# Selective state-space block, linear attention, retrieved experts and gated feed-forward network

A Trainium2 kernel in Tile, and a series of changes to it. Each change is traced through the code, then its result is given.

The kernel treats 4 x 1024 tokens as eight groups of 512. `first_group` prepares group 0; the loop over `NG * N` = 128 steps then runs two halves `q` each, in which Scalar forms `decay`, Pool forms `times_b`, Vector runs `tensor_tensor_scan` and TensorE serves `sum_up`. Beside the scan, `tick` advances the generators in `prep` (next group), `ends` (finish and norm) and `mlps`, one stage at a time. The `Pinned` wrappers keep the instructions issued through them on each engine in the order of the code, while tags with few slots and generated semaphores order writers and readers of SBUF and PSUM tiles. The attention, expert and feed-forward stages follow with pools of their own.

## The inputs

The reference program's inputs, by name, type and shape:

~~~text
L0_attn_a_resid: float32 [4, 1024, 256]
L0_attn_a_norm_w: float32 [256]
L0_attn_a_skip_w: float32 [512, 256]
L0_attn_a_in_w: float32 [512, 256]
L0_attn_a_conv_w: float32 [512, 4]
L0_attn_a_conv_b: float32 [512]
L0_attn_a_wd1: float32 [128, 512]
L0_attn_a_wd2: float32 [512, 128]
L0_attn_a_wd2_b: float32 [512]
L0_attn_a_wB: float32 [16, 512]
L0_attn_a_wC: float32 [16, 512]
L0_attn_a_A_log: float32 [512, 16]
L0_attn_a_W_D: float32 [512]
L0_attn_a_out_w: float32 [256, 512]
L0_attn_b_Wq: float32 [256, 256]
L0_attn_b_Wk: float32 [256, 256]
L0_attn_b_Wv: float32 [256, 256]
L0_attn_b_Wu: float32 [256, 256]
L0_attn_b_Wo: float32 [256, 256]
L0_ffn_W_q: float32 [256, 128]
L0_ffn_keys: float32 [2, 64, 64]
L0_ffn_down_embed: float32 [512, 256]
L0_ffn_up_embed: float32 [512, 256]
L0_ffn_gate_w: float32 [256, 1024]
L0_ffn_up_w: float32 [256, 1024]
L0_ffn_down_w: float32 [1024, 256]
~~~

## The kernel

This version passes the check below. Parts that the changes do not touch are left out, as marked.

~~~python
from contextlib import ExitStack
from types import SimpleNamespace
import numpy as np
import concourse.bacc as bacc
import concourse.bass as bass
import concourse.tile as tile
from concourse import mybir
from concourse.bass_utils import run_bass_kernel_spmd
from concourse.masks import make_identity
F32 = mybir.dt.float32
AF = mybir.ActivationFunctionType
ALU = mybir.AluOpType
AX = mybir.AxisListType
PSUM = bass.MemoryType.PSUM
DRAM = bass.MemoryType.DRAM
P = 128
B, L, D = 4, 1024, 256
NT = B * L
KD = D // P
G = 512
NG = NT // G
TG = G // P
E, N, R, KC = 512, 16, 128, 4
EC = E // P
NEXP, NKEY, TOPK, INTER = 512, 64, 8, 1024
XC = NEXP // P
IC = INTER // P
HEADS, DH = 16, 16
EPS = 1e-5
class Pinned:
    def __init__(self, tc, eng):
        self.tc, self.eng = tc, eng
    def __getattr__(self, name):
        f = getattr(self.eng, name)
        def call(*args, **kw):
            return self.tc.keep_in_program_order(f(*args, **kw))
        return call
class Net:
    def __init__(self, ctx, tc, io):
        self.tc, self.nc, self.io = tc, tc.nc, io
        nc = self.nc
        self.const = ctx.enter_context(tc.tile_pool(name="const", bufs=1))
        self.small = ctx.enter_context(tc.tile_pool(name="small", bufs=4))
        self.ident = self.const.tile([P, P], F32, tag="ident", name="ident")
        make_identity(nc, self.ident)
        self.eps = self.const.tile([P, 1], F32, tag="eps", name="eps")
        nc.vector.memset(self.eps, EPS)
        self.mhalf = self.const.tile([P, 1], F32, tag="mhalf", name="mhalf")
        nc.vector.memset(self.mhalf, -0.5)
    def load(self, pool, name, shape, src=None, eng=None):
        t = pool.tile(shape, F32, tag=f"w_{name}", name=f"w_{name}")
        (eng or self.nc.scalar).dma_start(out=t, in_=self.io[name] if src is None else src)
        return t
    def load_rows(self, pool, name, k, m, eng=None):
        src = self.io[name].rearrange("(k p) m -> p k m", p=P)
        return self.load(pool, name, [P, k, m], src, eng)
    def layernorm(self, g, out):
        nc, xg = self.nc, self.x[g]
        st = self.small.tile([P, TG, 6], F32, tag="bnst", name="bnst")
        mv = self.small.tile([P, TG, 2], F32, tag="bnmv", name="bnmv")
# ... lines 61 to 63 left out
        ri = self.small.tile([P, TG], F32, tag="ri", name="ri")
# ... lines 65 to 71 left out
    def transposed(self, pool, src, k):
        ps = pool.tile([P, G], F32, tag="mm", name="tr")
        for t in range(TG):
            self.nc.tensor.transpose(
                ps[:, t * P : (t + 1) * P], src[:, t, k * P : (k + 1) * P], self.ident
            )
        return ps
    def product(self, pool, pairs, m=P, n=G, tag="mm"):
        ps = pool.tile([m, n], F32, tag=tag, name="ps")
        for i, (lhsT, rhs) in enumerate(pairs):
            self.nc.tensor.matmul(
                ps, lhsT=lhsT, rhs=rhs, start=i == 0, stop=i == len(pairs) - 1
            )
        return ps
    def ssm(self, xs, hs, behind):
        nc, tc, io = self.nc, self.tc, self.io
        act, dve = Pinned(tc, nc.scalar), Pinned(tc, nc.vector)
        pool, pe, sp = Pinned(tc, nc.gpsimd), Pinned(tc, nc.tensor), Pinned(tc, nc.sync)
        xv = io["x"].rearrange("(g t p) d -> g p t d", p=P, t=TG)
        with ExitStack() as ctx:
            dram = ctx.enter_context(tc.tile_pool(name="ssm_dram", bufs=2, space=DRAM))
            late = ctx.enter_context(tc.tile_pool(name="ssm_late", bufs=1, side="right"))
            late2 = ctx.enter_context(tc.tile_pool(name="ssm_late2", bufs=2, side="right"))
            late3 = ctx.enter_context(tc.tile_pool(name="ssm_late3", bufs=3, side="right"))
            late4 = ctx.enter_context(tc.tile_pool(name="ssm_late4", bufs=4, side="right"))
            mm = ctx.enter_context(
                tc.tile_pool(name="ssm_mm", bufs=3, space=PSUM, side="right")
            )
            scan = ctx.enter_context(ExitStack())
            wp = scan.enter_context(tc.tile_pool(name="ssm_w", bufs=1))
            one = scan.enter_context(tc.tile_pool(name="ssm_one", bufs=1))
            two = scan.enter_context(tc.tile_pool(name="ssm_two", bufs=2))
            hp = scan.enter_context(tc.tile_pool(name="ssm_h", bufs=2, space=PSUM))
            ap = scan.enter_context(tc.tile_pool(name="ssm_a", bufs=3, space=PSUM))
            xw, gates, norms, bcds = {}, {}, {}, {}
            ended, gated_all, stored = {-2, -1}, {-2, -1}, set()
            def load_x(g):
                xw[g] = late4.tile([P, TG, D], F32, tag="x", name="xw")
                if g:
                    sp.dma_start(out=xw[g], in_=xv[g])
                else:
                    for t in range(TG):
                        sp.dma_start(out=xw[g][:, t, :], in_=xv[g][:, t, :])
            def weights(name):
                t = one.tile([P, KD, E], F32, tag="w4", name=name)
                sp.dma_start(out=t, in_=io[name].rearrange("(k p) m -> p k m", p=P))
                return t
            load_x(0)
            in_w0 = weights("in_wT")
            skip_w0 = late.tile([P, IC, G], F32, tag="av", name="skip_w0")[:, :KD, :]
            sp.dma_start(out=skip_w0, in_=io["skip_wT"].rearrange("(k p) m -> p k m", p=P))
            load_x(1)
            conv_w = self.load(wp, "conv_w", [P, EC, KC])
# ... lines 125 to 130 left out
            a_log = self.load(wp, "A_log", [P, EC, N])
            w_d_col = self.load(wp, "W_D", [P, EC])
            out_w = self.load_rows(late, "out_wT", EC, D)
            down_w = self.load_rows(late, "down_w", IC, D)
            a_neg = wp.tile([P, EC, N], F32, tag="a_neg", name="a_neg")
            state = wp.tile([P, EC, N], F32, tag="state", name="state")
            carry = wp.tile([P, EC, KC - 1], F32, tag="carry", name="carry")
            def rsqrt(out, v):
                pool.tensor_scalar(out, v, EPS, None, ALU.add)
                pool.tensor_tensor(out, out, self.mhalf.to_broadcast(list(out.shape)), ALU.pow)
            def moments(g):
                mv = late2.tile([P, TG, 2], F32, tag="mv", name="mv")
                for t in range(TG):
                    st = late2.tile([P, 6], F32, tag="st", name="st")
                    dve.bn_stats(st, xw[g][:, t, :])
                    dve.bn_aggr(mv[:, t, :], st)
                return mv
            def shift(s, mean, name):
                b = late2.tile([P, TG], F32, tag=name, name=name)
                pool.tensor_tensor(b, mean, s, ALU.mult)
                pool.tensor_scalar(b, b, -1.0, None, ALU.mult)
                return b
            def statistics(g):
                mv = moments(g)
                mean, var = mv[:, :, 0], mv[:, :, 1]
                yield
                s1 = late4.tile([P, TG], F32, tag="s1", name="s1")
                s2 = late4.tile([P, TG], F32, tag="s2", name="s2")
                rsqrt(s1, var)
                yield
                pool.tensor_tensor(s2, s1, s1, ALU.mult)
                pool.tensor_tensor(s2, s2, var, ALU.mult)
                rsqrt(s2, s2)
                yield
                pool.tensor_tensor(s2, s2, s1, ALU.mult)
                b1, b2 = shift(s1, mean, f"b1{g % 2}"), shift(s2, mean, f"b2{g % 2}")
                pool.tensor_scalar(s1, s1, 1.0, None, ALU.add)
                norms[g] = s1, b1, s2, b2
                yield
            def mul(ps, pairs, first=True, last=True):
                for i, (lhsT, rhs) in enumerate(pairs):
                    pe.matmul(
                        ps, lhsT=lhsT, rhs=rhs, start=first and i == 0,
                        stop=last and i == len(pairs) - 1,
                    )
            def bank(shape, name):
                return mm.tile(shape, F32, tag="mm", name=name)
            def silu_gate(g):
                act.activation(gates[g], gates[g], AF.Silu)
            def turn(src, k):
                ps = bank([P, G], "tr")
                for t in range(TG):
                    pe.transpose(
                        ps[:, t * P : (t + 1) * P], src[:, t, k * P : (k + 1) * P], self.ident
                    )
                return ps
            def normalised(g, out, s, b, ts=range(TG)):
                for t in ts:
                    st, bt = s[:, t : t + 1], b[:, t : t + 1]
                    act.activation(
                        out[:, t, :], xw[g][:, t, :], AF.Identity, scale=st, bias=bt
                    )
            def evac(out, ps, scale=None, bias=None):
                if scale is not None:
                    act.activation(out, ps, AF.Copy, scale=scale)
                elif bias is not None:
                    act.activation(out, ps, AF.Identity, bias=bias)
                else:
                    act.copy(out, ps)
            def begun(xc, t):
                ps = bank([P, E], "xdT")
                for c in range(EC):
                    pe.transpose(
                        ps[:, c * P : (c + 1) * P], xc[:, c, t * P : (t + 1) * P], self.ident
                    )
                return ps
            def prepare(g, got):
# ... lines 208 to 210 left out
                rn = one.tile([P, TG, D], F32, tag="rn", name="rn")
# ... lines 212 to 215 left out
                rnT = one.tile([P, KD, G], F32, tag="rnT", name="rnT")
                evac(rnT[:, 0, :], ps, scale=norm_w[:, 0:1])
                ps = turn(rn, 1)
                xin = one.tile([P, EC, KC - 1 + G], F32, tag="xe", name="xin")
# ... lines 220 to 225 left out
                def w_in(c):
                    ps = bank([P, G], "xin")
                    mul(ps, [(in_w[:, k, c * P : (c + 1) * P], rnT[:, k, :]) for k in range(KD)])
                    return ps
                xc = one.tile([P, EC, G], F32, tag="xc", name="xc")
# ... lines 231 to 238 left out
                def tap():
                    c, k = begun_taps.pop(0)
                    part, by = xin[:, c, k : k + G], conv_w[:, c, k : k + 1]
                    t = two.tile([P, G], F32, tag="tap", name="tap")
                    act.activation(t, part, AF.Copy, scale=by)
                    pool.tensor_tensor(xc[:, c, :], xc[:, c, :], t, ALU.add)
# ... lines 245 to 264 left out
                gate = late2.tile([P, EC, G], F32, tag="gate", name="gate")
                def w_skip(c):
                    ps = bank([P, G], "skip")
                    cs = slice(c * P, (c + 1) * P)
                    mul(ps, [(skip_w[:, k, cs], rnT[:, k, :]) for k in range(KD)])
                    return ps
# ... lines 271 to 286 left out
                dt1 = one.tile([P, G], F32, tag="db", name="dt1")
# ... lines 288 to 290 left out
                def z(c):
                    ps = bank([P, G], "z")
                    mul(ps, [(wd2[:, c * P : (c + 1) * P], dt1)])
                    return ps
                delta = two.tile([P, EC, G], F32, tag="delta", name="delta")
                dx = two.tile([P, EC, G], F32, tag="dx", name="dx")
                def step_sizes(c, ps):
                    evac(delta[:, c, :], ps, bias=wd2_b[:, c : c + 1])
                def by_x(c):
                    pool.tensor_tensor(dx[:, c, :], delta[:, c, :], xc[:, c, :], ALU.mult)
                def by_w_d(c):
                    evac(xc[:, c, :], xc[:, c, :], scale=w_d_col[:, c : c + 1])
                yield 1.8, 0.6
                bc = one.tile([P, EC, KC - 1 + G], F32, tag="xe", name="bc")[: 2 * N, 0, :G]
                evac(bc, ps)
                bcd = dram.tile([N, G], F32, tag="bcd", name="bcd")
# ... lines 307 to 321 left out
                cT = late2.tile([P, TG, N], F32, tag="cT", name="cT")
# ... lines 323 to 332 left out
                acc = late2.tile([P, TG, E], F32, tag="acc", name="acc")
# ... lines 334 to 345 left out
            def finish(g, acc):
                gate, xg = gates[g], xw[g]
                def turned(t):
                    ps = bank([P, EC, P], "yT")
                    for c in range(EC):
                        pe.transpose(ps[:, c, :], acc[:, t, c * P : (c + 1) * P], self.ident)
                    return ps
                yield 0.5, 0
                ps = turned(0)
                for t in range(TG):
# ... lines 356 to 358 left out
                    y = late.tile([P, EC, P], F32, tag="y", name="y")
# ... lines 360 to 371 left out
            def ask_w():
                i = asked_w[0]
                if i < NG * 2 * IC:
                    name = "gate_w" if i // IC % 2 == 0 else "up_w"
                    w = late3.tile([P, KD, P], F32, tag="gu", name=name)
# ... lines 377 to 380 left out
            def norm(g, got):
                yield 0, 0, 0, True
                mv = moments(g)
                ri = late2.tile([P, TG], F32, tag="ri", name="ri")
# ... lines 385 to 390 left out
                if g < NG - 1:
                    ln = one.tile([P, TG, D], F32, tag="rn", name="ln")
                else:
                    ln = late4.tile([P, TG, D], F32, tag="x", name="ln")
# ... lines 395 to 398 left out
                hT = late2.tile([P, KD, G], F32, tag="hT", name="hT")
# ... lines 400 to 407 left out
            def mlp(g, hT):
                xg = xw[g]
                ups = {}
                def raised(c, ps):
                    while ups:
                        by_up(min(ups))
                    if room[0] >= 0.8:
                        ups[c] = late2.tile([P, G], F32, tag="up", name="up_v")
# ... lines 416 to 421 left out
                def by_up(c):
                    pool.tensor_tensor(av[:, c, :], av[:, c, :], ups.pop(c), ALU.mult)
                def silu(c, ps):
                    t = late2.tile([P, G], F32, tag="up", name="tanh")
                    act.activation(t, ps, AF.Tanh, scale=0.5)
                    dve.scalar_tensor_tensor(av[:, c, :], t, 1.0, ps, ALU.add, ALU.mult)
                yield 0, 0
                av = late.tile([P, IC, G], F32, tag="av", name="av")
# ... lines 430 to 472 left out
            class Queue:
                def __init__(self):
                    self.all, self.cost = [], None
                def add(self, it):
                    self.all.append(it)
                def next_cost(self):
                    while self.cost is None and self.all:
                        self.cost = next(self.all[0], None)
                        if self.cost is None:
                            self.all.pop(0)
                    return self.cost
                def stage(self):
                    if self.next_cost() is not None:
                        self.cost = next(self.all[0], None)
                        if self.cost is None:
                            self.all.pop(0)
                def fits(self, pe_us, act_us):
                    c = self.next_cost()
                    return c is not None and c[0] <= pe_us and c[1] <= act_us
            prep, ends, mlps = Queue(), Queue(), Queue()
            def end(g):
                yield from finish(g, data[g][3])
                got = []
                yield from norm(g, got)
                mlps.add(mlp(g, *got))
            LONG, RATE, MOST = 4.0, 3.2, 4.6
            left, free, room, since, waited = [0.0], [0.0], [0.0], [9], [0]
            def tick(ahead):
                left[0] = min(left[0] + RATE, MOST)
                free[0], lump = min(free[0] + 2.7, 4.0), False
                room[0] = min(room[0] + 1.3, 1.9)
                light = all((q.next_cost() or (0, 0))[0] < 1 for q in (prep, ends))
                held = False
                for q, must in ((prep, True), (ends, False), (mlps, False), (mlps, False)):
                    c = q.next_cost()
                    if c is None or q is mlps and held:
                        continue
                    long = c[1] > LONG
                    if long and not must:
                        after = prep.next_cost()
                        if lump or since[0] < 2 or after is not None and after[1] > LONG:
                            continue
                    if len(c) > 3 and not lump and waited[0] < 2:
                        waited[0] += 1
                        continue
                    fits = c[0] <= left[0] and (c[1] <= max(free[0], 0.6) or long and free[0] > 1.0)
                    fits = fits and (len(c) < 3 or c[2] <= room[0])
                    held = held or q is ends and (c[0] > left[0] or c[0] > 0.5 and since[0] < 0)
                    if must or fits:
                        if long:
                            ahead()
                            lump, since[0] = True, -1
                        if len(c) > 3:
                            waited[0] = 0
                        q.stage()
                        left[0] -= c[0]
                        free[0] -= c[1]
                        room[0] -= c[2] if len(c) > 2 else 0
                        after = mlps.next_cost()
                        if q is mlps and (not light or c == (0, 0) or after and after[1]):
                            break
                since[0] += 1
            data = {}
            def first_group():
                mhalf = self.mhalf.to_broadcast([P, TG])
                mv = moments(0)
                mean, var = mv[:, :, 0], mv[:, :, 1]
                s1, s2 = (late4.tile([P, TG], F32, tag=n, name=n) for n in ("s1", "s2"))
                b1, b2 = (late2.tile([P, TG], F32, tag=f"{n}0", name=n) for n in ("b1", "b2"))
                dve.tensor_scalar(s1, var, EPS, None, ALU.add)
                pool.tensor_tensor(s1, s1, mhalf, ALU.pow)
                dve.tensor_tensor(s2, s1, s1, ALU.mult)
                dve.tensor_tensor(s2, s2, var, ALU.mult)
                dve.tensor_scalar(s2, s2, EPS, None, ALU.add)
                pool.tensor_tensor(s2, s2, mhalf, ALU.pow)
                dve.tensor_tensor(s2, s2, s1, ALU.mult)
                dve.scalar_tensor_tensor(b2, mean, -1.0, s2, ALU.mult, ALU.mult)
                rn = one.tile([P, TG, D], F32, tag="rn", name="rn")
                turned = [bank([P, G], "tr") for _ in range(KD)]
                for t in range(TG):
                    st, bt = s2[:, t : t + 1], b2[:, t : t + 1]
                    dve.tensor_scalar(rn[:, t, :], xw[0][:, t, :], st, bt, ALU.mult, ALU.add)
                    for k in range(KD):
                        pe.transpose(
                            turned[k][:, t * P : (t + 1) * P], rn[:, t, k * P : (k + 1) * P],
                            self.ident,
                        )
                rnT = one.tile([P, KD, G], F32, tag="rnT", name="rnT")
                dve.tensor_scalar(rnT[:, 0, :], turned[0], norm_w[:, 0:1], None, ALU.mult)
                evac(rnT[:, 1, :], turned[1], scale=norm_w[:, 1:2])
                act.activation(a_neg, a_log, AF.Exp)
                act.activation(a_neg, a_neg, AF.Copy, scale=-1.0)
                xin = one.tile([P, EC, KC - 1 + G], F32, tag="xe", name="xin")
                pool.memset(xin[:, :, : KC - 1], 0.0)
                xc = one.tile([P, EC, G], F32, tag="xc", name="xc")
                gate = late2.tile([P, EC, G], F32, tag="gate", name="gate")
                def raise_by(ps, w, c):
                    cs = slice(c * P, (c + 1) * P)
                    mul(ps, [(w[:, k, cs], rnT[:, k, :]) for k in range(KD)])
                    return ps
                def w_in(c):
                    if c < 3:
                        ps = bank([P, G], "xin")
                    else:
                        ps = hp.tile([P, G], F32, tag="hT", name="xin")
                    return raise_by(ps, in_w0, c)
                def w_skip(c):
                    if c:
                        ps = ap.tile([P, G], F32, tag="a", name="skip")
                    else:
                        ps = hp.tile([P, G], F32, tag="hT", name="skip")
                    return raise_by(ps, skip_w0, c)
                def taken(c, ps):
                    act.copy(xin[:, c, KC - 1 :], ps)
                    act.activation(
                        xc[:, c, :], ps, AF.Identity, scale=conv_w[:, c, KC - 1 :],
                        bias=conv_b[:, c : c + 1],
                    )
                    for k in range(KC - 1):
                        dve.scalar_tensor_tensor(
                            xc[:, c, :], xin[:, c, k : k + G], conv_w[:, c, k : k + 1],
                            xc[:, c, :], ALU.mult, ALU.add,
                        )
                xins = [w_in(c) for c in range(EC)]
                skips = [w_skip(0), w_skip(1)]
                taken(0, xins[0])
                taken(1, xins[1])
                sums = []
                for c in range(EC):
                    act.activation(xc[:, c, :], xc[:, c, :], AF.Silu)
                    if c + 2 < EC:
                        taken(c + 2, xins[c + 2])
                        skips.append(w_skip(c + 2))
                    if c == 0:
                        sums = bank([P, G], "dt1"), bank([2 * N, G], "bc")
                    at = c == 0, c == EC - 1
                    mul(sums[0], [(wd1[:, c, :], xc[:, c, :])], *at)
                    mul(sums[1], [(wbc[:, c, :], xc[:, c, :])], *at)
                act.copy(carry, xin[:, :, G:])
                numbers = statistics(1)
                next(numbers)
                dt1 = one.tile([P, G], F32, tag="db", name="dt1")
                dve.tensor_copy(dt1, sums[0])
                bc = one.tile([P, EC, KC - 1 + G], F32, tag="xe", name="bc")[: 2 * N, 0, :G]
                act.copy(bc, sums[1])
                bcd = dram.tile([N, G], F32, tag="bcd", name="bcd")
                sp.dma_start(out=bcd, in_=bc[:N, :])
                bcds[0] = bcd
                delta = two.tile([P, EC, G], F32, tag="delta", name="delta")
                dx = two.tile([P, EC, G], F32, tag="dx", name="dx")
                bts[0] = thr.tile([P, G], F32, tag="bt", name="bt")
                for c in range(EC):
                    ps = bank([P, G], "z")
                    mul(ps, [(wd2[:, c * P : (c + 1) * P], dt1)])
                    act.activation(delta[:, c, :], ps, AF.Softplus, bias=wd2_b[:, c : c + 1])
                    if c == 1:
                        b0 = hp.tile([P, G], F32, tag="hT", name="b0")
                        mul(b0, [(ones, bc[:1, :])])
                act.copy(bts[0], b0)
                for c in range(EC):
                    dve.tensor_copy(gate[:, c, :], skips[c])
                for c in range(EC):
                    dve.tensor_tensor(dx[:, c, :], delta[:, c, :], xc[:, c, :], ALU.mult)
                u = four.tile([P, 2, G], F32, tag="u", name="u")
                for c in range(2):
                    dve.tensor_tensor(u[:, c, :], dx[:, c, :], b0, ALU.mult)
                us[0] = u
                ps = bank([P, TG, 2 * N], "bcT")
                for t in range(TG):
                    pe.transpose(
                        ps[:, t, :], bc[:, t * P : (t + 1) * P], self.ident[: 2 * N, : 2 * N]
                    )
                cT = late2.tile([P, TG, N], F32, tag="cT", name="cT")
                acc = late2.tile([P, TG, E], F32, tag="acc", name="acc")
                data[0] = delta, dx, cT, acc
                gates[0] = gate
                times_b(1)
                for c in range(EC):
                    pool.tensor_scalar(
                        xc[:, c, :], xc[:, c, :], w_d_col[:, c : c + 1], None, ALU.mult
                    )
                for k in range(3):
                    decay(k)
                evac(cT, ps[:, :, N:])
                for t in range(TG):
                    evac(acc[:, t, :], begun(xc, t))
                for _ in numbers:
                    pass
                pool.tensor_tensor(b1, mean, s1, ALU.mult)
                pool.tensor_scalar(b1, b1, -1.0, None, ALU.mult)
                pool.tensor_scalar(s1, s1, 1.0, None, ALU.add)
                def shifted():
                    for t in (0, 2):
                        yield 0, 1.0
                        normalised(0, xw[0], s1, b1, (t, t + 1))
                mlps.add(shifted())
            thr = scan.enter_context(tc.tile_pool(name="ssm_thr", bufs=2))
            four = scan.enter_context(tc.tile_pool(name="ssm_four", bufs=4))
            ones = two.tile([P, G], F32, tag="tap", name="ones")[:1, :P]
            pool.memset(ones, 1.0)
            engines = SimpleNamespace(tensor=pe, vector=dve, scalar=act, gpsimd=pool, sync=sp)
            first_h = {}
            us, bts, decays = {}, {}, {}
            def row(s):
                if s < NG * N:
                    n = s % N
                    bts[s] = thr.tile([P, G], F32, tag="bt", name="bt")
                    sp.dma_start(
                        out=bts[s], in_=bcds[s // N][n : n + 1, :].partition_broadcast(P)
                    )
            def times_b(q):
                g, n, half = q // (2 * N), q // 2 % N, q % 2
                if g >= NG:
                    return
                dx = data[g][1]
                if half == 0:
                    row(q // 2 + 1)
                u = four.tile([P, 2, G], F32, tag="u", name="u")
                pool.tensor_tensor(
                    u, dx[:, 2 * half : 2 * half + 2, :],
                    bts[q // 2].unsqueeze(1).to_broadcast([P, 2, G]), ALU.mult,
                )
                us[q] = u
            def decay(k, spare=False):
                s, c = k // EC, k % EC
                if k not in decays and s < NG * N:
                    a = (one if spare else ap).tile([P, G], F32, tag="a", name="a")
                    n = s % N
                    act.activation(
                        a, data[s // N][0][:, c, :], AF.Exp, scale=a_neg[:, c, n : n + 1]
                    )
                    decays[k] = a
            def sum_up(s, h, half):
                g, n = s // N, s % N
                cT, acc = data[g][2:]
                for t in (2 * half, 2 * half + 1):
                    ps = hp.tile([P, E], F32, tag="hT", name="hT")
# ... lines 710 to 716 left out
            AHEAD = 3
# ... lines 718 to 726 left out
            for s in range(NG * N):
# ... lines 728 to 732 left out
                if n == 0 and g + 1 < NG:
                    for _ in stats:
                        pass
                    while ends.next_cost():
                        ends.stage()
                    data[g + 1] = []
                    prep.add(prepare(g + 1, data[g + 1]))
                if g == NG - 1 and n == N // 2:
                    silu_gate(g)
                h = two.tile([P, EC, G], F32, tag="h", name="h")
                for half in range(2):
# ... lines 744 to 746 left out
                    for i in range(2):
                        decay(2 * q + i)
                    for i in range(2):
                        c = 2 * half + i
                        dve.tensor_tensor_scan(
                            h[:, c, :], decays.pop(2 * q + i), u[:, i, :],
                            0.0 if first else state[:, c, n : n + 1], ALU.mult, ALU.add,
                        )
                    if kept_state is not None:
# ... lines 756 to 761 left out
                    if q % (2 * N) >= 27 and g + 2 < NG and g + 2 not in counted:
                        while g + 2 not in xw:
                            mlps.stage()
                        counted.add(g + 2)
                        stats = statistics(g + 2)
                    if next(stats, 0) is None:
                        room[0] -= 1
                    tick(lambda: (decay(2 * q + 2), decay(2 * q + 3, True), decay(2 * q + 4)))
                if g == NG - 1 and n == N // 2 + 1:
                    while g - 1 not in ended:
                        ends.stage()
                    t = late2.tile([P, EC, G], F32, tag="gate", name="asked")
                    for i in range(2):
                        first_h[i * NG // 2] = t[:, i * KD : (i + 1) * KD, :]
                        sp.dma_start(out=first_h[i * NG // 2], in_=hs[i * NG // 2])
                    key_w = late2.tile([P, TG, E], F32, tag="acc", name="key_w")
                if g == NG - 1 and n == N - 4:
                    self.key_weights(engines, self.w, key_w, bank)
                if first:
                    def kept_state(n=n, h=h):
                        act.copy(state[:, :, n : n + 1], h[:, :, G - 1 : G])
                before = h
            route0 = bank([P, 2, 2, 2 * NKEY], "route")
            self.scores(engines, self.w, 0, first_h, route0)
            for half in range(2):
# ... lines 787 to 789 left out
            behind(
                SimpleNamespace(
                    engines=engines, ends=ends, mlps=mlps, bank=bank, stored=stored,
                    route0=route0, first_h=first_h, key_w=key_w,
                )
            )
    def attention(self):
        nc, tc = self.nc, self.tc
        with ExitStack() as ctx:
            wp = ctx.enter_context(tc.tile_pool(name="at_w", bufs=1, reuse_waits="tile"))
            two = ctx.enter_context(tc.tile_pool(name="at_two", bufs=2, reuse_waits="tile"))
            mm = ctx.enter_context(tc.tile_pool(name="at_mm", bufs=4, space=PSUM, reuse_waits="tile"))
            kvp = ctx.enter_context(tc.tile_pool(name="at_kv", bufs=1, space=PSUM, reuse_waits="tile"))
            op = ctx.enter_context(tc.tile_pool(name="at_o", bufs=2, space=PSUM, reuse_waits="tile"))
            wq = self.load_rows(wp, "Wq", KD, D)
            wkv = wp.tile([P, KD, 2 * D], F32, tag="wkv", name="wkv")
# ... lines 806 to 812 left out
            mask = wp.tile([P, P // DH, DH], F32, tag="mask", name="mask")
# ... lines 814 to 824 left out
            BT = L // P
            def batch(b):
                groups = (2 * b, 2 * b + 1)
                hT = two.tile([P, KD, L], F32, tag="hT", name="hT")
                for i, g in enumerate(groups):
                    ln = two.tile([P, TG, D], F32, tag="ln", name="ln")
# ... lines 831 to 834 left out
                kv = [
                    kvp.tile([P, P], F32, tag=f"kv{c}", name=f"kv{c}") for c in range(KD)
                ]
                u = two.tile([P, BT, D], F32, tag="u", name="u")
                for t in range(BT):
                    ts = slice(t * P, (t + 1) * P)
                    ps = self.product(mm, [(hT[:, k, ts], wkv[:, k, :]) for k in range(KD)])
                    kk = two.tile([P, D], F32, tag="kk", name="kk")
                    nc.scalar.activation(kk, ps[:, :D], AF.Relu, scale=scale)
                    vv = two.tile([P, D], F32, tag="vv", name="vv")
# ... lines 845 to 854 left out
                qT = two.tile([P, KD, L], F32, tag="qT", name="qT")
# ... lines 856 to 868 left out
                kvb = two.tile([P, KD, P], F32, tag="kvb", name="kvb")
                for c in range(KD):
                    nc.vector.tensor_tensor(kvb[:, c, :], kv[c], mask, ALU.mult)
                o = two.tile([P, BT, D], F32, tag="o", name="o")
                ss = two.tile([P, BT, HEADS], F32, tag="oss", name="oss")
                for t in range(BT):
                    po = op.tile([P, D], F32, tag="o", name="po")
# ... lines 876 to 882 left out
                    sq = two.tile([P, D], F32, tag="sq", name="sq")
# ... lines 884 to 889 left out
                rt = two.tile([P, BT, HEADS], F32, tag="ort", name="ort")
# ... lines 891 to 900 left out
                for i, g in enumerate(groups):
                    oT = two.tile([P, KD, G], F32, tag="oT", name="oT")
# ... lines 903 to 921 left out
    def expert_weights(self, pool):
        nc = self.nc
        self.w = w = {}
        w["W_qT"] = pool.tile([P, D], F32, tag="w_q", name="w_q")
        self.asked = [(w["W_qT"], self.io["W_qT"])]
        w["keys"] = []
        for t in range(2):
            kb = pool.tile([P, 2, NKEY], F32, tag=f"keys{t}", name=f"keys{t}")
# ... lines 930 to 933 left out
        for name, step, n, base in (("steps", 1, TOPK, 0), ("down", -1, NKEY, -1)):
            w[name] = pool.tile([P, n], F32, tag=name, name=name)
# ... lines 936 to 939 left out
        w["below"] = pool.tile([P, TOPK, TOPK], F32, tag="below", name="below")
# ... lines 941 to 945 left out
        return w
    def key_weights(self, nc, w, out, bank):
        w["scores"] = []
        for t in range(2):
# ... lines 950 to 958 left out
    def mlp_weights(self, w, pool):
        w["gate_w"] = self.load_rows(pool, "gate_w", KD, INTER)
        w["up_w"] = self.load_rows(pool, "up_w", KD, INTER)
        w["down_w"] = self.load_rows(pool, "down_w", IC, D)
# ... lines 963 to 973 left out
    def route(self, nc, w, g, hT, pools, got, ps=None):
# ... lines 975 to 977 left out
        if ps is None:
            ps = mm.tile([P, 2, 2, 2 * NKEY], F32, tag="mm", name="route")
            self.scores(nc, w, g, hT, ps)
        yield
        r = sm.tile([P, 2 * M4, NKEY], F32, tag="r", name="r")
        nc.scalar.copy(r, ps.rearrange("p t m (h k) -> p (t m h) k", h=2))
        yield
        v = sm.tile([P, 2 * M4, TOPK], F32, tag="v", name="v")
# ... lines 986 to 988 left out
        d = sm.tile([P, 2 * M4, NKEY + TOPK], F32, tag="d", name="d")
# ... lines 990 to 998 left out
        def over(x, axis):
            return x.unsqueeze(axis).to_broadcast(sh)
        def pairs(name):
            return sm.tile([P, M4, TOPK * TOPK], F32, tag=name, name=name)
        def grid(x):
            return x.rearrange("p m (a b) -> p m a b", a=TOPK)
        def eights(name):
            return sm.tile([P, M4, TOPK], F32, tag=name, name=name)
# ... lines 1007 to 1024 left out
        zi = sm.tile([P, M4], F32, tag="zi", name="zi")
# ... lines 1026 to 1033 left out
        tb = tables.tile([P, M4, NEXP], F32, tag="tb", name="tb")
        tbv = tb.rearrange("p m (i j) -> p m i j", i=TOPK)
        def entries(m):
            for i in range(TOPK):
                nc.scalar.activation(
                    tbv[:, m, i, :], d[:, M4 + m, 0:NKEY], AF.Copy,
                    scale=ex[:, m, i : i + 1],
                )
        yield
        entries(0)
        eq = one.tile([P, M4, NKEY, TOPK], F32, tag="eq", name="eq")
# ... lines 1045 to 1051 left out
        code = sm.tile([P, M4, NKEY], F32, tag="code", name="code")
# ... lines 1053 to 1089 left out
        last = sm.tile([P, M4], F32, tag="last", name="last")
# ... lines 1091 to 1107 left out
    def spread(self, pool, tb, i):
        st = pool.tile([P, XC, P], F32, tag="st", name="st")
        for c in range(XC):
            self.nc.tensor.transpose(st[:, c, :], tb[:, i, c * P : (c + 1) * P], self.ident)
        return st
    def chosen(self, pool, stp, mm, w, h, table):
        nc = self.nc
        wt = pool.tile([P, XC, G], F32, tag="wt", name="wt")
# ... lines 1116 to 1140 left out
    def experts(self, w, xpool, xs, hs, rest):
        tc, nc, ends, mlps, bank = self.tc, rest.engines, rest.ends, rest.mlps, rest.bank
        with ExitStack() as ctx:
            def pool(name, bufs, **kw):
                return ctx.enter_context(
                    tc.tile_pool(name=name, bufs=bufs, reuse_waits="tile", **kw)
                )
# ... lines 1148 to 1154 left out
            key_w = xpool.tile([P, 2, KD, 2 * NKEY], F32, tag="key_w", name="key_w")
# ... lines 1156 to 1161 left out
            def load(into, g):
                while g == NG - 1 and ends.next_cost():
                    ends.stage()
                tag = "hT" if into is hT else f"ask{g // half}"
                into[g] = two.tile([P, KD, G], F32, tag=tag, name=tag)
                nc.sync.dma_start(out=into[g], in_=hs[g])
            def product(ps, pairs):
                for i, (lhsT, rhs) in enumerate(pairs):
                    nc.tensor.matmul(
                        ps, lhsT=lhsT, rhs=rhs, start=i == 0, stop=i == len(pairs) - 1
                    )
            def begin(g):
                tables[g] = []
                ps = None if g else rest.route0
                routes[g] = self.route(nc, w, g, asks, (one, one, one, rp), tables[g], ps)
                next(routes[g])
            def apply(g):
                h = hT.pop(g)
                wt = two.tile([P, XC, G], F32, tag="wt", name="wt")
                def emb(c):
                    ps = bank([P, G], "emb")
                    cs = slice(c * P, (c + 1) * P)
                    product(ps, [(w["down_embT"][:, k, cs], h[:, k, :]) for k in range(KD)])
                    return ps
                def silu(c, ps):
                    nc.scalar.activation(wt[:, c, :], ps, AF.Silu)
# ... lines 1188 to 1201 left out
                def rows(i):
                    st = stp.tile([P, XC, P], F32, tag="st", name="st")
# ... lines 1204 to 1208 left out
                def weigh(i, st):
                    part = wv[:, :, i // 2, :, i % 2]
                    nc.vector.tensor_tensor(part, part, st, ALU.mult)
# ... lines 1212 to 1220 left out
                def up(t):
                    ps = op.tile([P, D], F32, tag="o", name="o")
                    ts = slice(t * P, (t + 1) * P)
                    product(ps, [(wt[:, c, ts], w["up_emb"][:, c, :]) for c in range(XC)])
                    return ps
                def raised(t, ps):
                    xt = self.x[g][:, t, :]
                    nc.vector.tensor_tensor(xt, xt, ps, ALU.add)
# ... lines 1229 to 1238 left out
            COST = (0.9, 0.9, 1.7, 3.4, 3.4, 2.7, 1.7, 1.7)
            def beside(cost):
                left[0] = min(left[0] + 3.5, 6.0) - cost
                for q in (ends, mlps):
                    c = q.next_cost()
                    if c is not None and c[0] <= left[0]:
                        q.stage()
                        left[0] -= c[0]
# ... lines 1247 to 1252 left out
            for step in range(8 * NG + 6):
                g, k = step // 8, step % 8
                if k == 0 and g < NG:
# ... lines 1256 to 1258 left out
                    self.x[g] = xpool.tile([P, TG, D], F32, tag=f"x{g}", name=f"x{g}")
# ... lines 1260 to 1278 left out
    def ffn(self, w, out):
        nc, tc = self.nc, self.tc
        with ExitStack() as ctx:
            one = ctx.enter_context(tc.tile_pool(name="ff_one", bufs=1, reuse_waits="tile"))
            two = ctx.enter_context(tc.tile_pool(name="ff_two", bufs=2, reuse_waits="tile"))
            sm = ctx.enter_context(tc.tile_pool(name="ff_sm", bufs=2, reuse_waits="tile"))
            acts = ctx.enter_context(tc.tile_pool(name="ff_act", bufs=IC + 2, reuse_waits="tile"))
            mm = ctx.enter_context(tc.tile_pool(name="ff_mm", bufs=4, space=PSUM, reuse_waits="tile"))
            stp = ctx.enter_context(tc.tile_pool(name="ff_st", bufs=2, space=PSUM, reuse_waits="tile"))
            op = ctx.enter_context(tc.tile_pool(name="ff_o", bufs=2, space=PSUM, reuse_waits="tile"))
            hT = [None] * NG
            for g in (0, 4, 1, 5, 2, 6, 3, 7):
                h = one.tile([P, KD, G], F32, tag=f"hT{g}", name=f"hT{g}")
                ln = two.tile([P, TG, D], F32, tag="ln", name="ln")
# ... lines 1293 to 1297 left out
            def route(g):
                got = []
                for _ in self.route(nc, w, g, hT, (one, two, sm, mm), got):
                    pass
                return got[0]
            table = route(0)
            for g in range(NG):
                h = hT[g]
                act = []
                for c in range(IC):
# ... lines 1308 to 1310 left out
                    s = two.tile([P, G], F32, tag="s", name="s")
                    nc.scalar.activation(s, pg, AF.Silu)
                    a = acts.tile([P, G], F32, tag="act", name="act")
# ... lines 1314 to 1320 left out
    def store(self, out, g):
        ov = out.rearrange("(g t p) d -> g p t d", p=P, t=TG)
        self.nc.sync.dma_start(out=ov[g], in_=self.x[g])
def build(nc, io, out):
    with tile.TileContext(nc) as tc, ExitStack() as ctx:
        net = Net(ctx, tc, io)
        kept = ctx.enter_context(tc.tile_pool(name="kept", bufs=1, space=DRAM))
        xs = [kept.tile([P, TG, D], F32, tag=f"xs{g}", name=f"xs{g}") for g in range(NG)]
        hs = [kept.tile([P, KD, G], F32, tag=f"hs{g}", name=f"hs{g}") for g in range(NG)]
        w = net.expert_weights(ctx.enter_context(tc.tile_pool(name="ex_w", bufs=1)))
        def behind(rest):
            xpool = ctx.enter_context(tc.tile_pool(name="x", bufs=1, reuse_waits="tile"))
            net.experts(w, xpool, xs, hs, rest)
        net.ssm(xs, hs, behind)
        net.mlp_weights(
            w, ctx.enter_context(tc.tile_pool(name="ff_w", bufs=1, reuse_waits="tile"))
# ... lines 1337 to 1341 left out
    def cols(x):
        return x.reshape(-1, P, *x.shape[1:]).swapaxes(0, 1)
# ... lines 1344 to 1368 left out
def kernel(**inputs):
    arrays = layouts({k: np.asarray(v) for k, v in inputs.items()})
    nc = bacc.Bacc("TRN2", target_bir_lowering=False, num_devices=1)
    io = {
        k: nc.dram_tensor(f"in_{k}", x.shape, mybir.dt.from_np(x.dtype), kind="ExternalInput").ap()
        for k, x in arrays.items()
    }
    out = nc.dram_tensor("out_x", (NT, D), F32, kind="ExternalOutput").ap()
# ... lines 1377 to 1380 left out
~~~

## The check

Each version is built for the chip and then run in the instruction-level simulator with its race detector on. The run must end, and the outputs must be finite and agree with the reference within bounds. A version can fail by a data race (a PSUM bank conflict among them), a semaphore race, a deadlock, NaN or inf, wrong values, a read of memory that it has not written, or a refusal by the build. The simulator fills memory that was never written with NaN and refuses most reads of bytes that still belong to an earlier tile. Tile gives a tile its slot at its first write; tiles of one tag take their slots in the order in which the code first writes them, while other ready work may be reordered; a deadlock over slots is found when the kernel is built.

## Change 1, to the kernel above

This one passes the check and is taken as given; a later change starts from it.

~~~diff
--- before.py
+++ after.py
@@ -118,7 +118,8 @@
                 return t
             load_x(0)
             in_w0 = weights("in_wT")
-            skip_w0 = late.tile([P, IC, G], F32, tag="av", name="skip_w0")[:, :KD, :]
+            spare = late.tile([P, IC, G], F32, tag="av", name="skip_w0")
+            skip_w0 = spare[:, :KD, :]
             sp.dma_start(out=skip_w0, in_=io["skip_wT"].rearrange("(k p) m -> p k m", p=P))
             load_x(1)
             conv_w = self.load(wp, "conv_w", [P, EC, KC])
~~~

## Change 2, on top of change 1

This one passes the check and is taken as given; a later change starts from it.

~~~diff
--- before.py
+++ after.py
@@ -533,8 +533,11 @@
                         if q is mlps and (not light or c == (0, 0) or after and after[1]):
                             break
                 since[0] += 1
-            data = {}
+            data, starts = {}, []
             def first_group():
+                cold = hp.tile([P, E], F32, tag="hT", name="cold")
+                for i in range(48):
+                    pe.transpose(cold[:, :P], self.ident, self.ident)
                 mhalf = self.mhalf.to_broadcast([P, TG])
                 mv = moments(0)
                 mean, var = mv[:, :, 0], mv[:, :, 1]
@@ -558,7 +561,7 @@
                             turned[k][:, t * P : (t + 1) * P], rn[:, t, k * P : (k + 1) * P],
                             self.ident,
                         )
-                rnT = one.tile([P, KD, G], F32, tag="rnT", name="rnT")
+                rnT = spare[:, KD : 2 * KD, :]
                 dve.tensor_scalar(rnT[:, 0, :], turned[0], norm_w[:, 0:1], None, ALU.mult)
                 evac(rnT[:, 1, :], turned[1], scale=norm_w[:, 1:2])
                 act.activation(a_neg, a_log, AF.Exp)
@@ -577,12 +580,6 @@
                     else:
                         ps = hp.tile([P, G], F32, tag="hT", name="xin")
                     return raise_by(ps, in_w0, c)
-                def w_skip(c):
-                    if c:
-                        ps = ap.tile([P, G], F32, tag="a", name="skip")
-                    else:
-                        ps = hp.tile([P, G], F32, tag="hT", name="skip")
-                    return raise_by(ps, skip_w0, c)
                 def taken(c, ps):
                     act.copy(xin[:, c, KC - 1 :], ps)
                     act.activation(
@@ -595,7 +592,6 @@
                             xc[:, c, :], ALU.mult, ALU.add,
                         )
                 xins = [w_in(c) for c in range(EC)]
-                skips = [w_skip(0), w_skip(1)]
                 taken(0, xins[0])
                 taken(1, xins[1])
                 sums = []
@@ -603,15 +599,17 @@
                     act.activation(xc[:, c, :], xc[:, c, :], AF.Silu)
                     if c + 2 < EC:
                         taken(c + 2, xins[c + 2])
-                        skips.append(w_skip(c + 2))
                     if c == 0:
                         sums = bank([P, G], "dt1"), bank([2 * N, G], "bc")
                     at = c == 0, c == EC - 1
                     mul(sums[0], [(wd1[:, c, :], xc[:, c, :])], *at)
                     mul(sums[1], [(wbc[:, c, :], xc[:, c, :])], *at)
                 act.copy(carry, xin[:, :, G:])
-                numbers = statistics(1)
-                next(numbers)
+                for _ in statistics(1):
+                    pass
+                pool.tensor_tensor(b1, mean, s1, ALU.mult)
+                pool.tensor_scalar(b1, b1, -1.0, None, ALU.mult)
+                pool.tensor_scalar(s1, s1, 1.0, None, ALU.add)
                 dt1 = one.tile([P, G], F32, tag="db", name="dt1")
                 dve.tensor_copy(dt1, sums[0])
                 bc = one.tile([P, EC, KC - 1 + G], F32, tag="xe", name="bc")[: 2 * N, 0, :G]
@@ -629,10 +627,9 @@
                     if c == 1:
                         b0 = hp.tile([P, G], F32, tag="hT", name="b0")
                         mul(b0, [(ones, bc[:1, :])])
-                act.copy(bts[0], b0)
                 for c in range(EC):
-                    dve.tensor_copy(gate[:, c, :], skips[c])
-                for c in range(EC):
+                    if c == 2:
+                        dve.tensor_copy(bts[0], b0)
                     dve.tensor_tensor(dx[:, c, :], delta[:, c, :], xc[:, c, :], ALU.mult)
                 u = four.tile([P, 2, G], F32, tag="u", name="u")
                 for c in range(2):
@@ -648,25 +645,33 @@
                 data[0] = delta, dx, cT, acc
                 gates[0] = gate
                 times_b(1)
-                for c in range(EC):
+                for c in (0, 1):
                     pool.tensor_scalar(
                         xc[:, c, :], xc[:, c, :], w_d_col[:, c : c + 1], None, ALU.mult
                     )
-                for k in range(3):
-                    decay(k)
-                evac(cT, ps[:, :, N:])
-                for t in range(TG):
-                    evac(acc[:, t, :], begun(xc, t))
-                for _ in numbers:
-                    pass
-                pool.tensor_tensor(b1, mean, s1, ALU.mult)
-                pool.tensor_scalar(b1, b1, -1.0, None, ALU.mult)
-                pool.tensor_scalar(s1, s1, 1.0, None, ALU.add)
-                def shifted():
+                def rest():
                     for t in (0, 2):
                         yield 0, 1.0
                         normalised(0, xw[0], s1, b1, (t, t + 1))
-                mlps.add(shifted())
+                    for c in range(EC + 1):
+                        yield (1.7 if c < EC else 0), (0.6 if c else 0)
+                        if c:
+                            evac(gate[:, c - 1, :], skip)
+                        if c < EC:
+                            skip = raise_by(bank([P, G], "skip"), skip_w0, c)
+                def start(q):
+                    decay(2 * q + 2)
+                    decay(2 * q + 3)
+                    if q == 0:
+                        evac(cT, ps[:, :, N:])
+                        for c in (2, 3):
+                            evac(xc[:, c, :], xc[:, c, :], scale=w_d_col[:, c : c + 1])
+                        return
+                    pair = [(t, begun(xc, t)) for t in (2 * q - 2, 2 * q - 1)]
+                    for t, p in pair:
+                        evac(acc[:, t, :], p)
+                starts.append(start)
+                mlps.add(rest())
             thr = scan.enter_context(tc.tile_pool(name="ssm_thr", bufs=2))
             four = scan.enter_context(tc.tile_pool(name="ssm_four", bufs=4))
             ones = two.tile([P, G], F32, tag="tap", name="ones")[:1, :P]
@@ -767,7 +772,14 @@
                         stats = statistics(g + 2)
                     if next(stats, 0) is None:
                         room[0] -= 1
-                    tick(lambda: (decay(2 * q + 2), decay(2 * q + 3, True), decay(2 * q + 4)))
+                    if q < 3:
+                        starts[0](q)
+                    if q == 4:
+                        prep.stage()
+                    if q:
+                        tick(
+                            lambda: (decay(2 * q + 2), decay(2 * q + 3, True), decay(2 * q + 4))
+                        )
                 if g == NG - 1 and n == N // 2 + 1:
                     while g - 1 not in ended:
                         ends.stage()
~~~

## Change 3, on top of change 2

~~~diff
--- before.py
+++ after.py
@@ -613,7 +613,7 @@
                 dt1 = one.tile([P, G], F32, tag="db", name="dt1")
                 dve.tensor_copy(dt1, sums[0])
                 bc = one.tile([P, EC, KC - 1 + G], F32, tag="xe", name="bc")[: 2 * N, 0, :G]
-                act.copy(bc, sums[1])
+                dve.tensor_copy(bc, sums[1])
                 bcd = dram.tile([N, G], F32, tag="bcd", name="bcd")
                 sp.dma_start(out=bcd, in_=bc[:N, :])
                 bcds[0] = bcd
~~~

The change moves the evacuation of `sums[1]` into `bc` in `first_group` from the Scalar engine to the Vector engine. Two things are to be checked: whether the write of `bc` into the `xe` slot follows the last read of `xin`, including the copy to `carry`, and whether the pinned orders of `act` and `dve` leave no circular wait around `bc`.

`xin` and `bc` share tag `xe` of `one`, which has one slot. The accesses of `xin` are the Pool `memset`, the four `act.copy` calls of `taken`, its twelve `dve.scalar_tensor_tensor` reads and `act.copy(carry, xin[:, :, G:])`. All are issued above the `bc` tile, and the slot passes only when each has finished. `dve.tensor_copy(bc, sums[1])` is the first write of `bc`, so it waits for the act copy to `carry` by semaphore. The PSUM page of the Trainium skill allows Vector to read PSUM, so the source is legal.

On `dve` the copy stands behind the taps, the `bn_stats` of `statistics(1)` and the copy of `dt1`. It waits for act's `carry` copy; that stands behind four `Silu` calls, which wait for taps already earlier on `dve`. `sums[1]` comes from matmuls that read those results.

Afterwards the DMA to `bcd`, the `b0` matmul and the four transposes wait for `bc`, and `dve.tensor_copy(bts[0], b0)` follows it on `dve`. The `Softplus` calls need `dt1`, also copied earlier. Every wait points to an instruction issued before, so no circle forms.

Verdict: it passes the check.

Result: the version passed the check.

## Change 4, to the kernel above

~~~diff
--- before.py
+++ after.py
@@ -532,8 +532,11 @@
                         if q is mlps and (not light or c == (0, 0) or after and after[1]):
                             break
                 since[0] += 1
-            data = {}
+            data, starts = {}, []
             def first_group():
+                cold = hp.tile([P, E], F32, tag="hT", name="cold")
+                for i in range(48):
+                    pe.transpose(cold[:, :P], self.ident, self.ident)
                 mhalf = self.mhalf.to_broadcast([P, TG])
                 mv = moments(0)
                 mean, var = mv[:, :, 0], mv[:, :, 1]
~~~

The change adds an unused list `starts` and, at the head of `first_group`, 48 transposes of `self.ident` into a PSUM tile `cold` of tag `hT` that nothing reads. Two things are to be checked: whether `cold` gives up its slot so that the later `hT` tiles `xin`, `skip` and `b0` get theirs without a circular wait, and whether `self.ident` is written before the first transpose.

`hp` has two slots of tag `hT`. Their first writes now come in the order `cold`, `xin` for c = 3, `skip` for c = 0, `b0`. `cold` and `xin` take the two slots. `cold` is accessed only by its 48 transposes, which wait for nothing but `self.ident`, so its slot is free when they end; `skip` follows them on the pinned `pe` anyway. `b0` needs the slot of `xin`, whose two act reads in `taken(3, ...)` are issued before the `z` loop. No holder waits for a later tile. Each tile is one 2 KiB bank, and 3 `mm`, 2 `hT` and 3 `a` slots still make eight banks.

The transposes leave nothing that a later sum could add to: `mul` passes `start=first and i == 0`, and the PSUM page of the Trainium skill says that such a first matmul clears the bank's written-bits and overwrites.

`make_identity(nc, self.ident)` is issued when `Net` is built, before `ssm`. The tile lies in `const` and is an operand of each transpose, so the first waits for that write. `starts` has no reader.

Verdict: it passes the check.

Result: the version passed the check.

## Change 5, to the kernel above

~~~diff
--- before.py
+++ after.py
@@ -628,10 +628,9 @@
                     if c == 1:
                         b0 = hp.tile([P, G], F32, tag="hT", name="b0")
                         mul(b0, [(ones, bc[:1, :])])
-                act.copy(bts[0], b0)
                 for c in range(EC):
-                    dve.tensor_copy(gate[:, c, :], skips[c])
-                for c in range(EC):
+                    if c == 2:
+                        dve.tensor_copy(bts[0], b0)
                     dve.tensor_tensor(dx[:, c, :], delta[:, c, :], xc[:, c, :], ALU.mult)
                 u = four.tile([P, 2, G], F32, tag="u", name="u")
                 for c in range(2):
~~~

The change removes the loop that copies `skips` into `gate` in `first_group` and moves the copy of `b0` into `bts[0]` from the Scalar engine to the Vector engine, between the `dx` products. Two things are to be checked: whether `bts[0]` is written before `times_b(1)` reads it, and whether every element of group 0's `gate` is written before `silu_gate` or `finish` reads it.

`b0` is formed by a matmul in the `z` loop at c = 1. `dve.tensor_copy(bts[0], b0)` now stands between the `dx` products of c = 1 and c = 2, and `times_b(1)` is issued further down. Its Pool product reads `bts[q // 2]`, which is `bts[0]` for q = 1, so it waits for that copy. The `b0` matmul is issued before the copy and waits for nothing behind it. This place holds.

Group 0's `gate` is made by `late2.tile` in `first_group` and handed on as `gates[0] = gate`. Its only filling was `dve.tensor_copy(gate[:, c, :], skips[c])` for c = 0 to 3, the loop that the diff removes. The four `w_skip` products still go to PSUM, but nothing reads `skips`. `shifted` writes only `xw[0]`, and `prepare` fills another tile under its own group.

`act.activation(gates[g], gates[g], AF.Silu)` takes the tile as its own input, and `finish` takes it from `gates[g]`. With no earlier writer, the first such read meets `gate` bytes never written; on a chip group 0 would be gated by leftover data.

Verdict: it reads memory that it has not written, or goes out of bounds.

Result: the version read memory that it had not written, or went out of bounds.

~~~text
RuntimeError: Attempt to read data for sbuf tensor gate_227 (id: 47) accessed memory that's uninitialized
~~~
